# A change to a kernel

A Trainium2 kernel in Tile for eight cores. Each change is traced through the code before it is run; then its result is given, and at the end why.

## The inputs

From the reference program:

~~~python
kernel_name = 'mk_adaln_d1_jaxref_r8_41a9a2'
_drawn_inputs = setup_float32
def setup_float32(seed: int=0):
    np.random.seed(seed)
    _w = jnp.asarray
    def _L0_attn_setup():
        import jax, jax.numpy as jnp
        import numpy as np
        NUM_HEADS = 16
        key = jax.random.key(0)
        k1, k2, k3 = jax.random.split(key, 3)
        B, S, H = (2, 256, 256)
        x = jax.random.normal(k1, (B, S, H), dtype=jnp.float32)
        lim_qkv = (6.0 / (H + 3 * H)) ** 0.5
        lim_out = (6.0 / (H + H)) ** 0.5
        Wqkv = jax.random.uniform(k2, (3 * H, H), jnp.float32, -lim_qkv, lim_qkv)
        bqkv = jnp.zeros((3 * H,), jnp.float32)
        Wout = jax.random.uniform(k3, (H, H), jnp.float32, -lim_out, lim_out)
        bout = jnp.zeros((H,), jnp.float32)
        return {'x': x, 'Wqkv': Wqkv, 'bqkv': bqkv, 'Wout': Wout, 'bout': bout}
    _L0_attn_in = _L0_attn_setup()
    def _L0_ffn_setup():
        import jax, jax.numpy as jnp
        import numpy as np
        E, H, I = (8, 256, 512)
        TOP_K = 1
        B, S = (1, 256)
        key = jax.random.key(0)
        ks = jax.random.split(key, 7)
        std = 0.02
        return {'hidden_states': jax.random.normal(ks[0], (B, S, H), dtype=jnp.float32), 'router_w': jax.random.normal(ks[1], (E, H), dtype=jnp.float32) * std, 'gate_up_proj': jax.random.normal(ks[2], (E, H, 2 * I), dtype=jnp.float32) * std, 'down_proj': jax.random.normal(ks[3], (E, I, H), dtype=jnp.float32) * std, 'shared_gate_w': jax.random.normal(ks[4], (H, I), dtype=jnp.float32) * std, 'shared_up_w': jax.random.normal(ks[5], (H, I), dtype=jnp.float32) * std, 'shared_down_w': jax.random.normal(ks[6], (I, H), dtype=jnp.float32) * std}
    _L0_ffn_in = _L0_ffn_setup()
    _L0_c = _w((lambda *s: np.random.randn(*s).astype(np.float32) * 0.05)(4, 256))
    _L0_wmod = _w((lambda *s: np.random.randn(*s).astype(np.float32) * 0.05)(256, 6 * 256) * 256 ** (-0.5))
    _d = {'L0_attn_x': _L0_attn_in['x'], 'L0_attn_Wqkv': _L0_attn_in['Wqkv'], 'L0_attn_bqkv': _L0_attn_in['bqkv'], 'L0_attn_Wout': _L0_attn_in['Wout'], 'L0_attn_bout': _L0_attn_in['bout'], 'L0_ffn_router_w': _L0_ffn_in['router_w'], 'L0_ffn_gate_up_proj': _L0_ffn_in['gate_up_proj'], 'L0_ffn_down_proj': _L0_ffn_in['down_proj'], 'L0_ffn_shared_gate_w': _L0_ffn_in['shared_gate_w'], 'L0_ffn_shared_up_w': _L0_ffn_in['shared_up_w'], 'L0_ffn_shared_down_w': _L0_ffn_in['shared_down_w'], 'L0_c': _L0_c, 'L0_wmod': _L0_wmod}
    _x0 = _d['L0_attn_x']
    _d['L0_attn_x'] = jax.random.normal(jax.random.fold_in(jax.random.key(0), 1), (4, 512, 256), dtype=_x0.dtype)
    del _x0
    return _d
def setup_float32(seed=0):
    import zlib
    import numpy as np
    out = dict(_drawn_inputs(seed))
    spreads = {'L0_attn_bqkv': (0.0, 0.309), 'L0_attn_bout': (0.0, 0.332)}
    factors = {'L0_ffn_router_w': 8.0,
     'L0_ffn_gate_up_proj': 8.0,
     'L0_ffn_down_proj': 8.0,
     'L0_ffn_shared_gate_w': 8.0,
     'L0_ffn_shared_up_w': 8.0,
     'L0_ffn_shared_down_w': 8.0}
    for name, (base, spread) in spreads.items():
        noise = np.random.default_rng([zlib.crc32(name.encode()), seed]).standard_normal(out[name].shape)
        drawn = base * np.exp(spread * noise) if base else spread * noise
        out[name] = jnp.asarray(drawn.astype(out[name].dtype))
    for name, factor in factors.items():
        out[name] = (out[name] * factor).astype(out[name].dtype)
    return out
def setup_inputs():
    return {k: jnp.asarray(v).astype(jnp.bfloat16) for k, v in setup_float32(0).items()}
~~~

## The kernel

This version passes the check below. Parts that the changes do not touch are left out, as marked.

~~~python
from concourse import bass, mybir
import concourse.tile as tile
from concourse.libnrt import PhysicalAddress, get_dma_mask_from_physical, logical_to_physical_core_id
F32 = mybir.dt.float32
I32 = mybir.dt.int32
BF = mybir.dt.bfloat16
H16 = mybir.dt.float16
ACT = mybir.ActivationFunctionType
ALU = mybir.AluOpType
AX = mybir.AxisListType
ET = mybir.EngineType
SAFE_HI = 1.1420073898156842e26
SAFE_LO = 8.756510762696521e-27
def input_shard_spec():
    b = ("core_a", "core_b")
    return {
        "L0_attn_x": (b, None, None),
        "L0_c": (b, None),
    }
def kernel(tc, ins, outs):
    nc = tc.nc
    x_d = ins["L0_attn_x"]
# ... lines 23 to 35 left out
    V, A, P, G, S = nc.vector, nc.scalar, nc.tensor, nc.gpsimd, nc.sync
    import contextlib
    with contextlib.ExitStack() as st:
        cp = st.enter_context(tc.tile_pool(name="const", bufs=1))
        wp = st.enter_context(tc.tile_pool(name="work", bufs=2))
        ps = st.enter_context(tc.psum_pool(name="ps", bufs=1))
        def big(shape, dt, name):
            return ps.tile(shape, dt, tag="big", bufs=2, name=name)
        def ob(shape, dt, name):
            return ps.tile(shape, dt, tag="ob", bufs=2, name=name)
        def sm(shape, dt, name):
            return ps.tile(shape, dt, tag="sm", bufs=2, name=name)
        def T(shape, dt, name):
            return cp.tile(shape, dt, name=name)
# ... lines 50 to 55 left out
        A.dma_start(out=xt[:, 0:2], in_=xr[:, 0:2])
# ... lines 57 to 59 left out
        wq = T([128, 6, 256], BF, "wq")
# ... lines 61 to 69 left out
        xo = T([128, 2, 256], BF, "xo")
# ... lines 71 to 74 left out
        rw = T([8, 256], BF, "rw")
# ... lines 76 to 117 left out
        G.affine_select(out=idf[:], in_=idf[:], pattern=[[-1, 128]], compare_op=ALU.not_equal, fill=1.0, base=0, channel_multiplier=1)
        G.affine_select(out=mask2[:], in_=mask2[:], pattern=[[1, 2], [2, 64]], compare_op=ALU.is_ge, fill=0.0, base=0, channel_multiplier=-1)
        G.affine_select(out=Mc[:], in_=Mc[:], pattern=[[-16, 8]], compare_op=ALU.is_ge, fill=0.0, base=0, channel_multiplier=1)
        G.affine_select(out=Mc[:], in_=Mc[:], pattern=[[16, 8]], compare_op=ALU.is_ge, fill=0.0, base=15, channel_multiplier=-1)
        PN = [T([128, 16, 128], BF, "PN0"), T([128, 16, 128], BF, "PN1")]
# ... lines 123 to 126 left out
        def pool_consts():
            G.memset(Va[:, :, :, 16:17], 1.0)
            G.memset(PN[0][:, :, 0:64], 0.0)
            G.iota(iota_s[:], pattern=[[256, 8], [1, 64]], base=0, channel_multiplier=0, allow_small_or_imprecise_dtypes=True)
            for hf in range(2):
                G.iota(iota_p[hf * 64:(hf + 1) * 64, :], pattern=[[512, 4]], base=256 * hf, channel_multiplier=1, allow_small_or_imprecise_dtypes=True)
            G.iota(e256[:], pattern=[[2, 8]], base=0, channel_multiplier=0, allow_small_or_imprecise_dtypes=True)
            G.affine_select(out=tri[:], in_=tri[:], pattern=[[1, 128]], compare_op=ALU.is_gt, fill=0.0, base=0, channel_multiplier=-1)
            G.memset(PN[1][:, :, 0:64], 0.0)
        idb = T([128, 128], BF, "idb")
# ... lines 137 to 139 left out
        def keep_warm(p, n):
            for _ in range(n):
                P.matmul(p[:, 0:512], lhsT=warm[:, 0:128], rhs=warm[:], start=True, stop=True)
# ... lines 143 to 145 left out
        for k in range(2):
            P.matmul(pc[:, k:k + 1], lhsT=crow[:, 128 * k:128 * k + 128], rhs=one1[:], start=True, stop=True)
        keep_warm(pwarm, 3)
        par_p = P.partition_id() % 2
        ce = T([128, 2], F32, "ce")
        A.activation(ce[:], pc[:], ACT.Exp, scale=-1.0)
        cr = T([128, 2], F32, "cr")
        scf = T([128, 2], F32, "scf")
# ... lines 154 to 157 left out
        z1 = T([128, 4, 256], H16, "z1")
        hT = T([128, 2, 512], H16, "hT")
        def bn(t):
            V.bn_stats(st1[:, t, :], xt[:, t, :])
        def ag(t):
            V.bn_aggr(mv1[:, t, :], st1[:, t, :])
        def rstd1(hf):
            r = rs1[:, 2 * hf:2 * hf + 2]
            A.activation(r, mv1[:, 2 * hf:2 * hf + 2, 1], ACT.Ln, bias=eps[:])
        def rstd1b(hf):
            r = rs1[:, 2 * hf:2 * hf + 2]
            A.activation(r, r, ACT.Exp, scale=-0.5)
        def ln_z(hf):
            for t in (2 * hf, 2 * hf + 1):
                V.tensor_scalar(z1[:, t, :], xt[:, t, :], mv1[:, t, 0:1], rs1[:, t:t + 1], ALU.subtract, ALU.mult)
        def ln_T(hf):
            pp = []
            for k in range(2):
                p = ob([128, 256], H16, "hTp")
                for i in range(2):
                    P.transpose(p[:, i * 128:(i + 1) * 128], z1[:, 2 * hf + i, k * 128:(k + 1) * 128], idh[:])
                pp.append(p)
            return pp
        def ln_evac(hf, pp):
            sl = slice(256 * hf, 256 * hf + 256)
            V.tensor_scalar(hT[:, 0, sl], pp[0][:], mA[:, 2:3], mA[:, 0:1], ALU.mult, ALU.add)
            if hf:
                V.tensor_scalar(hT[:, 1, sl], pp[1][:], mA[:, 3:4], mA[:, 1:2], ALU.mult, ALU.add)
            else:
                A.activation(hT[:, 1, sl], pp[1][:], ACT.Identity, scale=mA[:, 3:4], bias=mA[:, 1:2])
        def modcols(base, name):
            p = sm([128, 4], F32, name + "_p")
            for i in range(4):
                for k in range(2):
                    P.matmul(p[:, i:i + 1], lhsT=wm[:, k, base + 128 * i: base + 128 * (i + 1)], rhs=schl[:, 0, k:k + 1], start=(k == 0), stop=(k == 1 and i < 2))
                if i >= 2:
                    P.matmul(p[:, i:i + 1], lhsT=ones_b[:], rhs=orow[:, 0:1], start=False, stop=True)
            m = T([128, 4], F32, name)
            A.copy(m[:], p[:])
            return m
        def wtrans(src, j0, name):
            p = sm([128, 2, 256], BF, name)
            for k in range(2):
                for j in range(2):
                    P.transpose(p[:, k, j * 128:(j + 1) * 128], src[:, j0 + j, k * 128:(k + 1) * 128], idb[:])
            return p
        bq16 = T([128, 256], H16, "bq16")
        wqkT = T([128, 2, 2, 256], H16, "wqkT")
        wvT = T([128, 2, 256], H16, "wvT")
        bn(0)
        bn(1)
        V.tensor_scalar(ce[:], ce[:], 1.0, None, ALU.add)
        ag(0)
        ag(1)
        V.reciprocal(cr[:], ce[:])
        rstd1(0)
        rstd1b(0)
        A.copy(Mh[:], Mc[:].unsqueeze(2).to_broadcast([128, 8, 128]))
        V.tensor_tensor(scf[:], pc[:], cr[:], ALU.mult)
        V.tensor_copy(schl[:, 0, :], scf[:])
        ln_z(0)
        V.tensor_tensor(schl[:, 1, :], scf[:], schl[:, 0, :], ALU.subtract)
        mA = modcols(0, "mA")
        ppa = ln_T(0)
        pq = wtrans(wq, 0, "pq")
        pk = wtrans(wq, 2, "pk")
        bn(2)
        ln_evac(0, ppa)
        V.tensor_scalar(wqkT[:, 0], pq[:], 0.25, None, ALU.mult)
        A.copy(wqkT[:, 1], pk[:])
        pxr = ob([128, 528], BF, "pxr")
        for k in range(2):
            for t in range(2):
                P.transpose(pxr[:, 256 * k + 128 * t:256 * k + 128 * t + 128], xo[:, t, k * 128:(k + 1) * 128], idb[:])
        for k in range(2):
            P.transpose(pxr[:, 512 + 8 * k:520 + 8 * k], rw[:, k * 128:(k + 1) * 128], idb[0:8, 0:8])
        xrT = T([128, 528], BF, "xrT")
        G.tensor_scalar(bq16[:], brow[:, 0:256], 0.25, None, ALU.mult)
        bn(3)
        ag(2)
        ag(3)
        pool_consts()
        mask = T([128, 64], BF, "mask")
# ... lines 241 to 243 left out
        KT = [T([128, 2, 256], H16, "KT0"), T([128, 2, 256], H16, "KT1")]
        def q_mm(hf):
            p = sm([128, 2, 128], F32, "qp")
            for g in range(2):
                for k in range(2):
                    own = hT[:, k, 256 * hf:256 * hf + 256].rearrange("p (i two) -> p two i", two=2)[:, bass.ds(par_p, 1)].rearrange("p a i -> p (a i)")
                    P.matmul(p[:, g, :], lhsT=wqkT[:, 0, k, 128 * g:128 * g + 128], rhs=own, start=(k == 0), stop=False)
                P.matmul(p[:, g, :], lhsT=bq16[:, 128 * g:128 * g + 128], rhs=ones_b[:], start=False, stop=True)
            return p
        def k_mm(hf):
            p = sm([128, 2, 256], F32, "kp")
            for g in range(2):
                for k in range(2):
                    P.matmul(p[:, g, :], lhsT=wqkT[:, 1, k, 128 * g:128 * g + 128], rhs=hT[:, k, 256 * hf:256 * hf + 256], start=(k == 0), stop=(k == 1))
            return p
        def v_mm(hf):
            p = sm([128, 2, 256], F32, "vp")
            for i in range(2):
                kb = 2 * hf + i
                for k in range(2):
                    P.matmul(p[:, i, :], lhsT=hT[:, k, kb * 128:(kb + 1) * 128], rhs=wvT[:, k, :], start=(k == 0), stop=(k == 1))
            return p
        def v_evac(hf, p):
            V.tensor_tensor(Va[:, 2 * hf:2 * hf + 2, :, 0:16], p[:].rearrange("p i (h d) -> p i h d", d=16),
                            bv[:].rearrange("p (h d) -> p h d", d=16).unsqueeze(1).to_broadcast([128, 2, 16, 16]), ALU.add)
        def q_expand(hf, g):
            V.tensor_tensor(Qm[hf][:, g], Mh[:], Qc[hf][:, g].unsqueeze(1).to_broadcast([128, 8, 128]), ALU.mult)
        PTs = {}
        def sc_mm(t, kb, g):
            p = big([128, 2, 512], F32, "s")
            kt = KT[kb // 2]
            for i in range(2):
                gg = i if g is None else g
                r = Qm[t][:, gg, :, 64:128] if g is None else Qm[t][:, gg, 4 * i:4 * i + 4, :]
                P.matmul(p[:, i, :], lhsT=kt[:, gg, (kb % 2) * 128:(kb % 2) * 128 + 128], rhs=r, start=True, stop=True)
            return p
        def exp_(t, kb, g, p):
            if g is None:
                A.activation(PN[t][:, :, 64:128], p[:].rearrange("p g (h m) -> p (g h) m", m=64), ACT.Exp)
                return
            pt = PTs[t, kb, g] = T([128, 8, 128], BF, f"PT{t}{kb}{g}")
            A.activation(pt[:], p[:].rearrange("p i (h m) -> p (i h) m", m=128), ACT.Exp)
        def mask_(t, kb, g):
            if g is None:
                v = PN[t][:, :, 64:128]
                V.tensor_tensor(v, v, mask[:].unsqueeze(1).to_broadcast([128, 16, 64]), ALU.mult)
            elif kb == 2 * t:
                v = PTs[t, kb, g][:, :, 0:64]
                V.tensor_tensor(v, v, mask[:].unsqueeze(1).to_broadcast([128, 8, 64]), ALU.mult)
# ... lines 293 to 295 left out
        def pv_mm(t, kb, g):
            hs = range(16) if g is None else range(8 * g, 8 * g + 8)
            us = U1 if t else U0
            for h in hs:
                l = PN[t][:, h, :] if g is None else PTs[t, kb, g][:, h % 8, :]
                P.matmul(O[t][:, 17 * h:17 * h + 17], lhsT=l, rhs=Va[:, kb, h, :], start=((t, kb, g) == us[0] and h == hs[0]), stop=((t, kb, g) == us[-1] and h == hs[-1]))
        sps = {}
        mg = T([128, 10], F32, "mg")
        mB, gv = mg[:, 0:4], mg[:, 4:10]
        gs = T([128, 4], F32, "gs")
        gcol = T([128, 4], F32, "gcol")
# ... lines 307 to 310 left out
        wos = T([128, 2, 256], H16, "wos")
        woT = T([128, 2, 256], H16, "woT")
        sdg = T([128, 4, 256], BF, "sdg")
        srow = T([128, 512], H16, "srow")
        wr = T([128, 2, 16], F32, "wr")
        w2 = T([128, 2, 8], F32, "w2")
        c8 = T([128, 8], F32, "c8")
        wosF = T([128, 2, 256], F32, "wosF")
        Mw = T([128, 2, 8], F32, "Mw")
        xoTf = T([128, 2, 256], F32, "xoTf")
        lgt = T([128, 2, 8], F32, "lgt")
        atTf = T([128, 2, 2, 128], F32, "atTf")
        def m_wr():
            for k in range(2):
                G.tensor_scalar(wr[:, k, 0:8], xrT[:, 512 + 8 * k:520 + 8 * k], mB[:, 2 + k:3 + k], None, ALU.mult)
                G.tensor_scalar(wr[:, k, 8:16], xrT[:, 512 + 8 * k:520 + 8 * k], mB[:, k:k + 1], None, ALU.mult)
        def m_xoT():
            for k in range(2):
                G.tensor_scalar(xoTf[:, k], xrT[:, 256 * k:256 * k + 256], gv[:, 4 + k:5 + k], None, ALU.add)
        def m_w2():
            p = sm([128, 16], F32, "pcl")
            for k in range(2):
                P.matmul(p[:], lhsT=ones_f[:], rhs=wr[:, k], start=(k == 0), stop=(k == 1))
            for k in range(2):
                V.scalar_tensor_tensor(w2[:, k], p[:, 0:8], -1.0 / 256.0, wr[:, k, 0:8], ALU.mult, ALU.add)
            V.tensor_copy(c8[:], p[:, 8:16])
        def m_M():
            p = sm([128, 2, 8], F32, "pM")
            for k in range(2):
                for j in range(2):
                    P.matmul(p[:, k], lhsT=wosF[:, j, 128 * k:128 * k + 128], rhs=w2[:, j], start=(j == 0), stop=(j == 1))
            V.tensor_copy(Mw[:], p[:])
        sbr, cbr = srow[:, 0:256], srow[:, 256:512]
        def m_gates():
            p = big([128, 10], F32, "pgm")
            for i in range(4):
                for k in range(2):
                    P.matmul(p[:, i:i + 1], lhsT=wm[:, k, 768 + 128 * i:896 + 128 * i], rhs=schl[:, 0, k:k + 1], start=(k == 0), stop=(k == 1 and i < 2))
                if i >= 2:
                    P.matmul(p[:, i:i + 1], lhsT=ones_b[:], rhs=orow[:, 0:1], start=False, stop=True)
            for j in range(4):
                base = (512, 640, 1280, 1408)[j]
                n = 0
                for a in range(2):
                    for k in range(2):
                        P.matmul(p[:, 4 + j:5 + j], lhsT=wm[:, k, base:base + 128], rhs=schl[:, a, k:k + 1], start=(n == 0), stop=(n == 3))
                        n += 1
            for j in range(2):
                P.matmul(p[:, 8 + j:9 + j], lhsT=bor[:, 128 * j:128 * j + 128], rhs=ones_b[:, 0:1], start=True, stop=True)
            return p
        def m_gates2(p):
            V.tensor_copy(mg[:], p[:])
        def m_gates3():
            G.tensor_scalar(gs[:], gv[:, 0:4], 0.0, 2.0, ALU.is_ge, ALU.mult)
            G.tensor_scalar(gs[:], gs[:], -1.0, None, ALU.add)
            G.tensor_tensor(gcol[:], gv[:, 0:4], gs[:], ALU.mult)
            G.tensor_scalar(gcol[:], gcol[:], 0.25, None, ALU.max)
            G.tensor_tensor(gcol[:], gcol[:], gs[:], ALU.mult)
            G.tensor_tensor(gv[:, 4:6], gv[:, 4:6], gcol[:, 0:2], ALU.mult)
            m_wr()
            for j in range(2):
                G.tensor_scalar(wos[:, j], wo[:, j], gcol[:, j:j + 1], None, ALU.mult)
            m_xoT()
            for j in range(2):
                G.tensor_scalar(dbo[:, j], idh[:], gv[:, 4 + j:5 + j], None, ALU.mult)
            for j in range(4):
                G.tensor_scalar(dmb[:, j], idh[:], mB[:, j:j + 1], None, ALU.mult)
            for j in range(2):
                G.tensor_scalar(dgb[:, j], idh[:], gcol[:, 2 + j:3 + j], None, ALU.mult)
        def m_gb():
            p = sm([128, 256], F32, "pgb")
            for j in range(2):
                P.matmul(p[:, 128 * j:128 * j + 128], lhsT=ones_h[:], rhs=dgb[:, j], start=True, stop=True)
            return p
        def m_gb2(p):
            A.copy(gb[:], p[:])
        def m_sdg():
            G.tensor_tensor(sdg[:], sdn[:], gb[:].unsqueeze(1).to_broadcast([128, 4, 256]), ALU.mult)
        def m_rows():
            p = sm([128, 512], F32, "prow")
            for j in range(4):
                P.matmul(p[:, 128 * j:128 * j + 128], lhsT=ones_h[:], rhs=dmb[:, j], start=True, stop=True)
            return p
        def m_wo():
            p = sm([128, 2, 256], H16, "pw")
            for k in range(2):
                for j in range(2):
                    P.transpose(p[:, k, j * 128:(j + 1) * 128], wos[:, j, k * 128:(k + 1) * 128], idh[:])
            V.tensor_copy(woT[:], p[:])
        x1 = T([128, 2, 256], F32, "x1")
        h2 = T([128, 2, 256], BF, "h2")
        h2T = T([128, 2, 256], BF, "h2T")
# ... lines 403 to 405 left out
        at = T([128, 2, 16, 16], H16, "at")
        atT = T([128, 2, 2, 128], H16, "atT")
        z2 = T([128, 2, 256], H16, "z2")
        h2a = T([128, 2, 256], H16, "h2a")
        mv = T([128, 2, 2], F32, "mv")
        s2 = T([128, 2, 6], F32, "s2")
        rs = T([128, 2], F32, "rs")
        pst = {}
        def p_norm(t):
            o = O[t][:, 0:272].rearrange("p (h d) -> p h d", d=17)
            V.reciprocal(rcp[:, t], o[:, :, 16])
            V.tensor_tensor(at[:, t], o[:, :, 0:16], rcp[:, t].unsqueeze(2).to_broadcast([128, 16, 16]), ALU.mult)
        def p_tr(t, pool):
            pt = pool([128, 2, 128], H16, "atTp")
            for k in range(2):
                P.transpose(pt[:, k, :], at[:, t].rearrange("p h d -> p (h d)")[:, k * 128:(k + 1) * 128], idh[:])
            V.tensor_copy(atT[:, t], pt[:])
            A.copy(atTf[:, t], pt[:])
        def p_res(t, pool):
            px = pool([128, 256], F32, "px")
            pst["px", t] = px
            P.matmul(px[:], lhsT=idb[:], rhs=xo[:, t, :], start=True, stop=False)
            for j in range(2):
                P.matmul(px[:, 128 * j:128 * j + 128], lhsT=ones_h[:], rhs=dbo[:, j], start=False, stop=False)
        def p_out(t):
            px = pst["px", t]
            for k in range(2):
                P.matmul(px[:], lhsT=atT[:, t, k, :], rhs=woT[:, k, :], start=False, stop=(k == 1))
        def p_st(t):
            V.bn_stats(s2[:, t], pst["px", t][:])
            V.bn_aggr(mv[:, t], s2[:, t])
        def p_rs(t):
            A.activation(rs[:, t:t + 1], mv[:, t, 1:2], ACT.Ln, bias=eps[:])
            A.activation(rs[:, t:t + 1], rs[:, t:t + 1], ACT.Exp, scale=-0.5)
        def p_z2(t):
            px = pst["px", t]
            V.tensor_scalar(z2[:, t], px[:], mv[:, t, 0:1], rs[:, t:t + 1], ALU.subtract, ALU.mult)
        def p_h2(t):
            p_h2a(t)
            V.tensor_tensor(h2[:, t, :], h2a[:, t], sbr, ALU.add)
        def p_h2a(t):
            V.tensor_tensor(h2a[:, t], z2[:, t], cbr, ALU.mult)
        def p_x1(t):
            A.copy(x1[:, t, :], pst["px", t][:])
        def p_hT(t, pool):
            p = pool([128, 2, 128], BF, "h2Tp")
            for k in range(2):
                P.transpose(p[:, k, :], h2[:, t, k * 128:(k + 1) * 128], idb[:])
            A.copy(h2T[:, :, t * 128:(t + 1) * 128], p[:])
        def p_lg(t):
            pl = sm([128, 8], F32, "pl")
            pst["pl", t] = pl
            for k in range(2):
                P.matmul(pl[:], lhsT=xoTf[:, k, t * 128:(t + 1) * 128], rhs=w2[:, k, :], start=(k == 0), stop=False)
            for k in range(2):
                P.matmul(pl[:], lhsT=atTf[:, t, k, :], rhs=Mw[:, k, :], start=False, stop=(k == 1))
        def p_logit(t):
            V.scalar_tensor_tensor(lgt[:, t], pst["pl", t][:], rs[:, t:t + 1], c8[:], ALU.mult, ALU.add)
        def p_max(t):
            V.tensor_reduce(lgm[:, t:t + 1], lgt[:, t], AX.X, ALU.max)
        def p_oh(t):
            V.tensor_scalar(oh[:, t, :], lgt[:, t], lgm[:, t:t + 1], None, ALU.is_ge)
        sid = T([128, 2], F32, "sid")
        srk = T([128, 2, 8], F32, "srk")
        sc = T([128, 2], F32, "sc")
        D = T([128, 2, 512], BF, "D")
        sidb = T([128, 2, 128], H16, "sidb")
        def rank(t):
            p = sm([128, 8], F32, "pcs")
            if t:
                P.matmul(p[:], lhsT=ones_b[:], rhs=oh[:, 0, :], start=True, stop=False)
            P.matmul(p[:], lhsT=ones_h[:], rhs=e256[:], start=(t == 0), stop=False)
            P.matmul(p[:], lhsT=tri[:], rhs=oh[:, t, :], start=False, stop=True)
            V.scalar_tensor_tensor(srk[:, t], p[:], 0.0, oh[:, t], ALU.add, ALU.mult, accum_out=sid[:, t:t + 1])
        def score(t):
            A.activation(sc[:, t:t + 1], lgm[:, t:t + 1], ACT.Tanh, scale=0.5)
        def score2(t):
            V.tensor_scalar(sc[:, t:t + 1], sc[:, t:t + 1], 0.5, 0.5, ALU.mult, ALU.add)
        def mkD(t):
            V.tensor_scalar(D[:, t, :], iota_s[:].rearrange("p e r -> p (e r)"), sid[:, t:t + 1], sc[:, t:t + 1], ALU.is_equal, ALU.mult)
        O = [ob([128, 512], F32, "O0"), ob([128, 512], F32, "O1")]
        qp = q_mm(0)
        kp = k_mm(0)
        rstd1(1)
        A.copy(Qc[0][:, 0], qp[:, 0])
        rstd1b(1)
        A.copy(Qc[0][:, 1], qp[:, 1])
        A.copy(KT[0][:], kp[:])
        A.copy(xrT[:], pxr[:])
        q_expand(0, 0)
        sps[0] = sc_mm(*units[0])
        exp_(*units[0], sps[0])
        ln_z(1)
        ppb = ln_T(1)
        gp = m_gates()
        q_expand(0, 1)
        ln_evac(1, ppb)
        m_gates2(gp)
        sps[1] = sc_mm(*units[1])
        qp1 = q_mm(1)
        V.tensor_copy(Qc[1][:], qp1[:])
        keep = {}
        def ex(u):
            exp_(*units[u], sps[u])
        def sc_(u):
            sps[u] = sc_mm(*units[u])
        def pv_(u):
            pv_mm(*units[u])
        def mk(u):
            mask_(*units[u])
        m_gates3()
        sc_(2)
        pv = wtrans(wq, 4, "pv")
        q_expand(1, 0)
        mk(0)
        q_expand(1, 1)
        V.tensor_copy(wvT[:], pv[:])
        kp = k_mm(1)
        ex(1)
        sc_(3)
        V.tensor_copy(KT[1][:], kp[:])
        mk(1)
        vp = v_mm(0)
        ex(2)
        sc_(4)
        v_evac(0, vp)
        ex(3)
        sc_(5)
        mk(2)
        pv_(0)
        pv_(1)
        vp = v_mm(1)
        ex(4)
        sc_(6)
        pv_(2)
        p_norm(0)
        v_evac(1, vp)
        pv_(3)
        m_wo()
        m_w2()
        ex(5)
        sc_(7)
        mk(5)
        p_tr(0, sm)
        pv_(4)
        ex(6)
        sc_(8)
        mk(6)
        pv_(5)
        p_res(0, ob)
        p_out(0)
        p_st(0)
        ex(7)
        sc_(9)
        mk(7)
        pv_(6)
        V.tensor_copy(wosF[:], wos[:])
        m_M()
        ex(8)
        pv_(7)
        pr = m_rows()
        ex(9)
        p_rs(0)
        p_lg(0)
        pv_(8)
        A.copy(srow[:], pr[:])
        pv_(9)
        pg = big([128, 4, 256], F32, "pg")
        pu = big([128, 4, 256], F32, "pu")
        def sh_gu(w, p, t, fs=range(4)):
            sl = slice(t * 128, (t + 1) * 128)
            for f in fs:
                for k in range(2):
                    P.matmul(p[:, f, sl], lhsT=sgu[:, k, w, f * 128:(f + 1) * 128], rhs=h2T[:, k, sl], start=(k == 0), stop=(k == 1))
        sact = T([128, 4, 256], BF, "sact")
        sil = T([128, 4, 256], BF, "sil")
        xs = T([128, 2, 512], BF, "xs")
        wsc = T([128, 1], F32, "wsc")
# ... lines 584 to 589 left out
        G.tensor_scalar(fa[:], rc32, SAFE_LO, None, ALU.is_ge)
        G.tensor_scalar(fc[:], rc32, SAFE_HI, None, ALU.is_le)
        G.tensor_tensor(fa[:], fa[:], fc[:], ALU.mult)
        G.tensor_scalar(fb[:, 0:32], fa[:], -1.0, 1.0, ALU.mult, ALU.add)
        p_logit(0)
        p_z2(0)
        p_res(1, ob)
        p_tr(1, sm)
        p_max(0)
        p_h2a(0)
        A.activation(wsc[:], lgm[:, 0:1], ACT.Exp, scale=-1.0)
        p_oh(0)
        p_out(1)
        V.tensor_tensor(h2[:, 0, :], h2a[:, 0], sbr, ALU.add)
        p_hT(0, sm)
        p_st(1)
        p_rs(1)
        A.preload_act_table_set("silu_and_others")
        rank(0)
        p_lg(1)
        V.tensor_scalar(wsc[:], wsc[:], 1.0, None, ALU.add)
        sh_gu(0, pg, 0)
        sh_gu(1, pu, 0)
        V.reciprocal(sc[:, 0:1], wsc[:])
        mkD(0)
        p_logit(1)
        p_z2(1)
        p_max(1)
        p_h2a(1)
        p_oh(1)
        V.tensor_tensor(h2[:, 1, :], h2a[:, 1], sbr, ALU.add)
        p_x1(0)
        score(1)
        rank(1)
        p_hT(1, sm)
        score2(1)
        mkD(1)
        p_x1(1)
        gbp = m_gb()
        pxs = [ob([128, 512], F32, "pxs0"), ob([128, 512], F32, "pxs1")]
        for t in range(2):
            for k in range(2):
                P.matmul(pxs[k][:], lhsT=h2[:, t, k * 128:(k + 1) * 128], rhs=D[:, t, :], start=(t == 0), stop=(t == 1))
            if t == 0:
                sh_gu(0, pg, 1)
        sh_gu(1, pu, 1)
        for t in range(2):
            sl_ = slice(128 * t, 128 * t + 128)
            A.activation(sil[:, :, sl_], pg[:, :, sl_], ACT.Silu)
        V.tensor_tensor(sact[:, :, 0:128], sil[:, :, 0:128], pu[:, :, 0:128], ALU.mult)
        for c in range(2):
            V.tensor_copy(xs[:, 0, 256 * c:256 * c + 256], pxs[0][:, 256 * c:256 * c + 256])
            A.copy(xs[:, 1, 256 * c:256 * c + 256], pxs[1][:, 256 * c:256 * c + 256])
        V.tensor_copy(fi[:], sid[:])
        V.tensor_tensor(sact[:, :, 128:256], sil[:, :, 128:256], pu[:, :, 128:256], ALU.mult)
        V.tensor_scalar(fi[:], fi[:], 192, None, ALU.bitwise_and)
        V.tensor_copy(sidb[:], sid[:].unsqueeze(2).to_broadcast([128, 2, 128]))
        V.tensor_copy(fb[:, 32:34], fi[:])
        m_gb2(gbp)
        srf = T([128, 256], F32, "srf")
        DT = T([128, 4, 256], BF, "DT")
        def mkDT(pr_):
            G.tensor_scalar(DT[:, pr_, :], srf[:], iota_p[:, pr_:pr_ + 1], None, ALU.is_equal)
        Y = [ob([128, 256], F32, "Y0"), ob([128, 256], F32, "Y1")]
        act = T([128, 8, 4, 64], BF, "act")
        ysb = T([128, 4, 256], BF, "ysb")
        def ex_gu(pr_):
            p = big([128, 2, 8, 64], F32, "eg")
            for i in range(2):
                e = 2 * pr_ + i
                for f in range(8):
                    for k in range(2):
                        P.matmul(p[:, i, f, :], lhsT=gu[:, e, k, f * 128:(f + 1) * 128], rhs=xs[:, k, 64 * e:64 * e + 64], start=(k == 0), stop=(k == 1))
            sl = wp.tile([128, 2, 4, 64], BF, name="sl")
            n = 2 if pr_ == 3 else 1
            for i in range(n):
                A.activation(sl[:, i:i + 3 - n], p[:, i:i + 3 - n, 0:4, :], ACT.Silu)
            for i in range(n):
                V.tensor_tensor(act[:, 2 * pr_ + i:2 * pr_ + i + 3 - n], sl[:, i:i + 3 - n], p[:, i:i + 3 - n, 4:8, :], ALU.mult)
        def ex_dn(pr_):
            py = sm([128, 256], F32, "py")
            for i in range(2):
                e = 2 * pr_ + i
                for f in range(4):
                    P.matmul(py[64 * i:64 * i + 64, :], lhsT=act[:, e, f, :], rhs=dn[:, e, f, :], start=(f == 0), stop=(f == 3), tile_position=(0, 64 * i))
            V.tensor_tensor(ysb[:, pr_, :], py[:], gb[:], ALU.mult)
        def ex_sc(pr_):
            for t in range(2):
                ex_sc1(pr_, t)
        def ex_sc1(pr_, t):
            P.matmul(Y[t][:], lhsT=DT[:, pr_, t * 128:(t + 1) * 128], rhs=ysb[:, pr_, :], start=False, stop=(pr_ == 3))
        ex_gu(0)
        psr = sm([128, 2, 128], F32, "psr")
        for t in range(2):
            P.matmul(psr[:, t, :], lhsT=sidb[:, t, :], rhs=idh[:], start=True, stop=True)
        A.copy(srf[:], psr[:].rearrange("p t i -> p (t i)"))
        pfl = sm([1, 34], F32, "pfl")
        P.matmul(pfl[:], lhsT=ones_b[:, 0:1], rhs=fb[:], start=True, stop=True)
        ffl = T([1, 1], F32, "ffl")
        flag_t = T([1, 1], I32, "flag_t")
        m_sdg()
        for pr_ in range(4):
            mkDT(pr_)
        ex_gu(1)
        for t in range(2):
            for f in range(4):
                P.matmul(Y[t][:], lhsT=sact[:, f, t * 128:(t + 1) * 128], rhs=sdg[:, f, :], start=(f == 0), stop=False)
        V.tensor_reduce(ffl[:], pfl[:], AX.X, ALU.add)
        ex_gu(2)
        V.tensor_copy(flag_t[:], ffl[:])
        ex_dn(0)
        ex_dn(1)
        flag = nc.values_load(flag_t[:], min_val=0, max_val=1 << 20, skip_runtime_bounds_check_because="a count")
        ex_gu(3)
        ex_sc(0)
        ex_sc(1)
# ... lines 706 to 710 left out
        def slow():
# ... lines 712 to 720 left out
            for t in range(2):
                for h in range(16):
                    g = h // 8
                    p = big([128, 512], F32, "ss")
                    for kb in range(2):
                        P.matmul(p[:, 256 * kb:256 * kb + 256], lhsT=Qm[t][:, g, h % 8, :], rhs=KT[kb][:, g, :], start=True, stop=True)
                    V.tensor_tensor(sm_s[:], p[:], mneg[:, t, bass.ds(par_v, 1), :].rearrange("p a k -> p (a k)"), ALU.add)
                    V.tensor_reduce(sm_m[:], sm_s[:], AX.X, ALU.max)
                    V.tensor_scalar(sm_m[:], sm_m[:], -1.0, None, ALU.mult)
                    A.activation(sm_p[:], sm_s[:], ACT.Exp, bias=sm_m[:])
                    pt = sm([128, 4, 128], BF, "st")
                    for kb in range(4):
                        P.transpose(pt[:, kb, :], sm_p[:, 128 * kb:128 * kb + 128], idb[:])
                    V.tensor_copy(sm_t[:], pt[:])
                    po = sm([128, 17], F32, "so")
                    for kb in range(4):
                        P.matmul(po[:], lhsT=sm_t[:, kb, :], rhs=Va[:, kb, h, :], start=(kb == 0), stop=(kb == 3))
                    V.reciprocal(sm_r[:], po[:, 16:17])
                    V.tensor_scalar(at[:, t, h, :], po[:, 0:16], sm_r[:], None, ALU.mult)
            for t in range(2):
                p_tr(t, sm)
                p_res(t, big)
                p_out(t)
                p_st(t)
                p_rs(t)
                p_lg(t)
                p_logit(t)
                p_max(t)
                p_oh(t)
                p_z2(t)
                p_h2(t)
                p_x1(t)
                p_hT(t, sm)
                score(t)
                score2(t)
# ... lines 756 to 761 left out
            for e in range(9):
                if e < 8:
                    px_ = sm([128, 2, 256], F32, "dpx")
                    for t in range(2):
                        V.tensor_scalar(de[:], oh[:, t, :], sc[:, t:t + 1], None, ALU.mult)
                        V.tensor_scalar(dg[:], idf[:], de[:, e:e + 1], None, ALU.mult)
                        for k in range(2):
                            P.matmul(px_[:, k, 128 * t:128 * t + 128], lhsT=h2[:, t, k * 128:(k + 1) * 128], rhs=dg[:], start=True, stop=True)
                    V.tensor_copy(dx[:], px_[:])
                x_, wd = (dx, dn[:, e]) if e < 8 else (h2T, sdn[:])
                ph = [big([128, 4, 256], F32, "dpg"), big([128, 4, 256], F32, "dpu")]
                for w in range(2):
                    for f in range(4):
                        for k in range(2):
                            wl = gu[:, e, k, 512 * w + 128 * f:512 * w + 128 * f + 128] if e < 8 else sgu[:, k, w, 128 * f:128 * f + 128]
                            P.matmul(ph[w][:, f, :], lhsT=wl, rhs=x_[:, k, :], start=(k == 0), stop=(k == 1))
                A.activation(ds_[:], ph[0][:], ACT.Silu)
# ... lines 779 to 796 left out
                def phys(lg):
                    return logical_to_physical_core_id(lg, arm.node_id_4, trn_type="TRN2")
# ... lines 799 to 812 left out
~~~

## The check

Each version is built for the chip and then run in the instruction-level simulator with its race detector on. The run must end, and the outputs must be finite and agree with the reference within bounds. A version can fail by a data race, a semaphore race, a deadlock, NaN or inf, wrong values, a read of memory that it has not written, or a refusal by the build. The simulator fills memory that was never written with NaN and refuses most reads of bytes that still belong to an earlier tile. Tile gives a tile its slot at its first write; tiles of one tag take their slots in the order in which the code first writes them, while other ready work may be reordered; a deadlock over slots is found when the kernel is built.

## Change 1, to the kernel above

~~~diff
--- before.py
+++ after.py
@@ -181,10 +181,7 @@
         def ln_evac(hf, pp):
             sl = slice(256 * hf, 256 * hf + 256)
             V.tensor_scalar(hT[:, 0, sl], pp[0][:], mA[:, 2:3], mA[:, 0:1], ALU.mult, ALU.add)
-            if hf:
-                V.tensor_scalar(hT[:, 1, sl], pp[1][:], mA[:, 3:4], mA[:, 1:2], ALU.mult, ALU.add)
-            else:
-                A.activation(hT[:, 1, sl], pp[1][:], ACT.Identity, scale=mA[:, 3:4], bias=mA[:, 1:2])
+            A.activation(hT[:, 1, sl], pp[1][:], ACT.Identity, scale=mA[:, 3:4], bias=mA[:, 1:2])
         def modcols(base, name):
             p = sm([128, 4], F32, name + "_p")
             for i in range(4):
@@ -225,13 +222,6 @@
         ln_evac(0, ppa)
         V.tensor_scalar(wqkT[:, 0], pq[:], 0.25, None, ALU.mult)
         A.copy(wqkT[:, 1], pk[:])
-        pxr = ob([128, 528], BF, "pxr")
-        for k in range(2):
-            for t in range(2):
-                P.transpose(pxr[:, 256 * k + 128 * t:256 * k + 128 * t + 128], xo[:, t, k * 128:(k + 1) * 128], idb[:])
-        for k in range(2):
-            P.transpose(pxr[:, 512 + 8 * k:520 + 8 * k], rw[:, k * 128:(k + 1) * 128], idb[0:8, 0:8])
-        xrT = T([128, 528], BF, "xrT")
         G.tensor_scalar(bq16[:], brow[:, 0:256], 0.25, None, ALU.mult)
         bn(3)
         ag(2)
@@ -320,13 +310,23 @@
         xoTf = T([128, 2, 256], F32, "xoTf")
         lgt = T([128, 2, 8], F32, "lgt")
         atTf = T([128, 2, 2, 128], F32, "atTf")
+        rwT = T([128, 2, 8], F32, "rwT")
+        def m_rw():
+            p = sm([128, 2, 8], BF, "pr")
+            for k in range(2):
+                P.transpose(p[:, k, :], rw[:, k * 128:(k + 1) * 128], idb[0:8, 0:8])
+            V.tensor_copy(rwT[:], p[:])
         def m_wr():
             for k in range(2):
-                G.tensor_scalar(wr[:, k, 0:8], xrT[:, 512 + 8 * k:520 + 8 * k], mB[:, 2 + k:3 + k], None, ALU.mult)
-                G.tensor_scalar(wr[:, k, 8:16], xrT[:, 512 + 8 * k:520 + 8 * k], mB[:, k:k + 1], None, ALU.mult)
+                G.tensor_scalar(wr[:, k, 0:8], rwT[:, k], mB[:, 2 + k:3 + k], None, ALU.mult)
+                G.tensor_scalar(wr[:, k, 8:16], rwT[:, k], mB[:, k:k + 1], None, ALU.mult)
         def m_xoT():
-            for k in range(2):
-                G.tensor_scalar(xoTf[:, k], xrT[:, 256 * k:256 * k + 256], gv[:, 4 + k:5 + k], None, ALU.add)
+            p = sm([128, 2, 256], BF, "pxr")
+            for k in range(2):
+                for t in range(2):
+                    P.transpose(p[:, k, 128 * t:128 * t + 128], xo[:, t, k * 128:(k + 1) * 128], idb[:])
+            for k in range(2):
+                V.tensor_scalar(xoTf[:, k], p[:, k], gv[:, 4 + k:5 + k], None, ALU.add)
         def m_w2():
             p = sm([128, 16], F32, "pcl")
             for k in range(2):
@@ -359,7 +359,7 @@
                 P.matmul(p[:, 8 + j:9 + j], lhsT=bor[:, 128 * j:128 * j + 128], rhs=ones_b[:, 0:1], start=True, stop=True)
             return p
         def m_gates2(p):
-            V.tensor_copy(mg[:], p[:])
+            A.copy(mg[:], p[:])
         def m_gates3():
             G.tensor_scalar(gs[:], gv[:, 0:4], 0.0, 2.0, ALU.is_ge, ALU.mult)
             G.tensor_scalar(gs[:], gs[:], -1.0, None, ALU.add)
@@ -367,10 +367,9 @@
             G.tensor_scalar(gcol[:], gcol[:], 0.25, None, ALU.max)
             G.tensor_tensor(gcol[:], gcol[:], gs[:], ALU.mult)
             G.tensor_tensor(gv[:, 4:6], gv[:, 4:6], gcol[:, 0:2], ALU.mult)
-            m_wr()
             for j in range(2):
                 G.tensor_scalar(wos[:, j], wo[:, j], gcol[:, j:j + 1], None, ALU.mult)
-            m_xoT()
+            m_wr()
             for j in range(2):
                 G.tensor_scalar(dbo[:, j], idh[:], gv[:, 4 + j:5 + j], None, ALU.mult)
             for j in range(4):
@@ -420,47 +419,52 @@
             for k in range(2):
                 P.transpose(pt[:, k, :], at[:, t].rearrange("p h d -> p (h d)")[:, k * 128:(k + 1) * 128], idh[:])
             V.tensor_copy(atT[:, t], pt[:])
-            A.copy(atTf[:, t], pt[:])
-        def p_res(t, pool):
-            px = pool([128, 256], F32, "px")
+            if t:
+                A.copy(atTf[:, t], pt[:])
+            else:
+                G.tensor_copy(atTf[:, t], atT[:, t])
+        def p_res(t, px, first=True):
             pst["px", t] = px
-            P.matmul(px[:], lhsT=idb[:], rhs=xo[:, t, :], start=True, stop=False)
+            P.matmul(px, lhsT=idb[:], rhs=xo[:, t, :], start=first, stop=False)
             for j in range(2):
                 P.matmul(px[:, 128 * j:128 * j + 128], lhsT=ones_h[:], rhs=dbo[:, j], start=False, stop=False)
         def p_out(t):
             px = pst["px", t]
             for k in range(2):
-                P.matmul(px[:], lhsT=atT[:, t, k, :], rhs=woT[:, k, :], start=False, stop=(k == 1))
+                P.matmul(px, lhsT=atT[:, t, k, :], rhs=woT[:, k, :], start=False, stop=(k == 1))
         def p_st(t):
-            V.bn_stats(s2[:, t], pst["px", t][:])
+            V.bn_stats(s2[:, t], pst["px", t])
             V.bn_aggr(mv[:, t], s2[:, t])
         def p_rs(t):
             A.activation(rs[:, t:t + 1], mv[:, t, 1:2], ACT.Ln, bias=eps[:])
             A.activation(rs[:, t:t + 1], rs[:, t:t + 1], ACT.Exp, scale=-0.5)
         def p_z2(t):
             px = pst["px", t]
-            V.tensor_scalar(z2[:, t], px[:], mv[:, t, 0:1], rs[:, t:t + 1], ALU.subtract, ALU.mult)
+            V.tensor_scalar(z2[:, t], px, mv[:, t, 0:1], rs[:, t:t + 1], ALU.subtract, ALU.mult)
         def p_h2(t):
             p_h2a(t)
             V.tensor_tensor(h2[:, t, :], h2a[:, t], sbr, ALU.add)
         def p_h2a(t):
             V.tensor_tensor(h2a[:, t], z2[:, t], cbr, ALU.mult)
         def p_x1(t):
-            A.copy(x1[:, t, :], pst["px", t][:])
+            A.copy(x1[:, t, :], pst["px", t])
         def p_hT(t, pool):
             p = pool([128, 2, 128], BF, "h2Tp")
             for k in range(2):
                 P.transpose(p[:, k, :], h2[:, t, k * 128:(k + 1) * 128], idb[:])
             A.copy(h2T[:, :, t * 128:(t + 1) * 128], p[:])
         def p_lg(t):
-            pl = sm([128, 8], F32, "pl")
+            p_lgx(t, sm([128, 8], F32, "pl")[:], True)
+            p_lga(t)
+        def p_lgx(t, pl, first):
             pst["pl", t] = pl
             for k in range(2):
-                P.matmul(pl[:], lhsT=xoTf[:, k, t * 128:(t + 1) * 128], rhs=w2[:, k, :], start=(k == 0), stop=False)
-            for k in range(2):
-                P.matmul(pl[:], lhsT=atTf[:, t, k, :], rhs=Mw[:, k, :], start=False, stop=(k == 1))
+                P.matmul(pl, lhsT=xoTf[:, k, t * 128:(t + 1) * 128], rhs=w2[:, k, :], start=(first and k == 0), stop=False)
+        def p_lga(t):
+            for k in range(2):
+                P.matmul(pst["pl", t], lhsT=atTf[:, t, k, :], rhs=Mw[:, k, :], start=False, stop=(k == 1))
         def p_logit(t):
-            V.scalar_tensor_tensor(lgt[:, t], pst["pl", t][:], rs[:, t:t + 1], c8[:], ALU.mult, ALU.add)
+            V.scalar_tensor_tensor(lgt[:, t], pst["pl", t], rs[:, t:t + 1], c8[:], ALU.mult, ALU.add)
         def p_max(t):
             V.tensor_reduce(lgm[:, t:t + 1], lgt[:, t], AX.X, ALU.max)
         def p_oh(t):
@@ -491,16 +495,15 @@
         rstd1b(1)
         A.copy(Qc[0][:, 1], qp[:, 1])
         A.copy(KT[0][:], kp[:])
-        A.copy(xrT[:], pxr[:])
         q_expand(0, 0)
+        gp = m_gates()
+        m_gates2(gp)
         sps[0] = sc_mm(*units[0])
         exp_(*units[0], sps[0])
         ln_z(1)
         ppb = ln_T(1)
-        gp = m_gates()
         q_expand(0, 1)
         ln_evac(1, ppb)
-        m_gates2(gp)
         sps[1] = sc_mm(*units[1])
         qp1 = q_mm(1)
         V.tensor_copy(Qc[1][:], qp1[:])
@@ -513,63 +516,71 @@
             pv_mm(*units[u])
         def mk(u):
             mask_(*units[u])
+        m_rw()
         m_gates3()
+        q_expand(1, 0)
         sc_(2)
-        pv = wtrans(wq, 4, "pv")
-        q_expand(1, 0)
-        mk(0)
+        kp = k_mm(1)
         q_expand(1, 1)
-        V.tensor_copy(wvT[:], pv[:])
-        kp = k_mm(1)
         ex(1)
         sc_(3)
         V.tensor_copy(KT[1][:], kp[:])
-        mk(1)
-        vp = v_mm(0)
+        pv = wtrans(wq, 4, "pv")
+        V.tensor_copy(wvT[:], pv[:])
+        mk(0)
         ex(2)
         sc_(4)
+        vp = v_mm(0)
+        mk(1)
         v_evac(0, vp)
         ex(3)
         sc_(5)
         mk(2)
         pv_(0)
         pv_(1)
-        vp = v_mm(1)
         ex(4)
         sc_(6)
+        vp = v_mm(1)
         pv_(2)
         p_norm(0)
         v_evac(1, vp)
         pv_(3)
-        m_wo()
-        m_w2()
         ex(5)
         sc_(7)
+        m_wo()
         mk(5)
         p_tr(0, sm)
         pv_(4)
         ex(6)
         sc_(8)
         mk(6)
+        px = ob([128, 2, 256], F32, "px")
+        pst["px", 0], pst["px", 1] = px[:, 0], px[:, 1]
+        p_res(0, px[:, 0])
+        p_out(0)
         pv_(5)
-        p_res(0, ob)
-        p_out(0)
         p_st(0)
+        m_w2()
         ex(7)
         sc_(9)
         mk(7)
         pv_(6)
+        m_xoT()
         V.tensor_copy(wosF[:], wos[:])
+        ex(8)
         m_M()
-        ex(8)
         pv_(7)
         pr = m_rows()
+        p_lg(0)
         ex(9)
         p_rs(0)
-        p_lg(0)
         pv_(8)
         A.copy(srow[:], pr[:])
+        gbp = m_gb()
+        m_gb2(gbp)
+        p_res(1, px[:, 1])
         pv_(9)
+        p_lgx(1, O[1][:, 288:296], True)
         pg = big([128, 4, 256], F32, "pg")
         pu = big([128, 4, 256], F32, "pu")
         def sh_gu(w, p, t, fs=range(4)):
@@ -593,7 +604,6 @@
         G.tensor_scalar(fb[:, 0:32], fa[:], -1.0, 1.0, ALU.mult, ALU.add)
         p_logit(0)
         p_z2(0)
-        p_res(1, ob)
         p_tr(1, sm)
         p_max(0)
         p_h2a(0)
@@ -601,12 +611,13 @@
         p_oh(0)
         p_out(1)
         V.tensor_tensor(h2[:, 0, :], h2a[:, 0], sbr, ALU.add)
+        p_x1(0)
         p_hT(0, sm)
         p_st(1)
         p_rs(1)
         A.preload_act_table_set("silu_and_others")
+        p_lga(1)
         rank(0)
-        p_lg(1)
         V.tensor_scalar(wsc[:], wsc[:], 1.0, None, ALU.add)
         sh_gu(0, pg, 0)
         sh_gu(1, pu, 0)
@@ -618,14 +629,12 @@
         p_h2a(1)
         p_oh(1)
         V.tensor_tensor(h2[:, 1, :], h2a[:, 1], sbr, ALU.add)
-        p_x1(0)
         score(1)
         rank(1)
         p_hT(1, sm)
         score2(1)
         mkD(1)
         p_x1(1)
-        gbp = m_gb()
         pxs = [ob([128, 512], F32, "pxs0"), ob([128, 512], F32, "pxs1")]
         for t in range(2):
             for k in range(2):
@@ -636,16 +645,14 @@
         for t in range(2):
             sl_ = slice(128 * t, 128 * t + 128)
             A.activation(sil[:, :, sl_], pg[:, :, sl_], ACT.Silu)
-        V.tensor_tensor(sact[:, :, 0:128], sil[:, :, 0:128], pu[:, :, 0:128], ALU.mult)
         for c in range(2):
             V.tensor_copy(xs[:, 0, 256 * c:256 * c + 256], pxs[0][:, 256 * c:256 * c + 256])
             A.copy(xs[:, 1, 256 * c:256 * c + 256], pxs[1][:, 256 * c:256 * c + 256])
         V.tensor_copy(fi[:], sid[:])
-        V.tensor_tensor(sact[:, :, 128:256], sil[:, :, 128:256], pu[:, :, 128:256], ALU.mult)
+        V.tensor_tensor(sact[:], sil[:], pu[:], ALU.mult)
         V.tensor_scalar(fi[:], fi[:], 192, None, ALU.bitwise_and)
         V.tensor_copy(sidb[:], sid[:].unsqueeze(2).to_broadcast([128, 2, 128]))
         V.tensor_copy(fb[:, 32:34], fi[:])
-        m_gb2(gbp)
         srf = T([128, 256], F32, "srf")
         DT = T([128, 4, 256], BF, "DT")
         def mkDT(pr_):
@@ -687,6 +694,7 @@
         P.matmul(pfl[:], lhsT=ones_b[:, 0:1], rhs=fb[:], start=True, stop=True)
         ffl = T([1, 1], F32, "ffl")
         flag_t = T([1, 1], I32, "flag_t")
+        V.tensor_reduce(ffl[:], pfl[:], AX.X, ALU.add)
         m_sdg()
         for pr_ in range(4):
             mkDT(pr_)
@@ -694,9 +702,8 @@
         for t in range(2):
             for f in range(4):
                 P.matmul(Y[t][:], lhsT=sact[:, f, t * 128:(t + 1) * 128], rhs=sdg[:, f, :], start=(f == 0), stop=False)
-        V.tensor_reduce(ffl[:], pfl[:], AX.X, ALU.add)
+        V.tensor_copy(flag_t[:], ffl[:])
         ex_gu(2)
-        V.tensor_copy(flag_t[:], ffl[:])
         ex_dn(0)
         ex_dn(1)
         flag = nc.values_load(flag_t[:], min_val=0, max_val=1 << 20, skip_runtime_bounds_check_because="a count")
@@ -739,7 +746,7 @@
                     V.tensor_scalar(at[:, t, h, :], po[:, 0:16], sm_r[:], None, ALU.mult)
             for t in range(2):
                 p_tr(t, sm)
-                p_res(t, big)
+                p_res(t, big([128, 256], F32, "spx")[:])
                 p_out(t)
                 p_st(t)
                 p_rs(t)
~~~

### Trace

1. The diff in order.
 - `ln_evac`: the `hT[:, 1, ...]` half always on ScalarE.
 - `pxr`/`xrT` block (tag "ob") removed.
 - New `rwT` and `m_rw` ("sm" tile "pr"); `m_wr` reads `rwT`; `m_xoT` transposes into an "sm" tile and evacuates on V.
 - `m_gates2` on A; `m_wr` after `wos` in `m_gates3`; `m_xoT` leaves it.
 - `p_tr`: for t=0, `atTf` is copied by G from `atT`.
 - `p_res` takes an AP; `p_lg` splits into `p_lgx` and `p_lga`.
 - Schedule: `m_gates` earlier; many calls moved; one "ob" tile `px` [128,2,256] for both halves; `p_lgx(1)` writes `O[1][:, 288:296]`; `m_gb` earlier.
 - Tail: `p_x1(0)` earlier, one `sact` multiply, `ffl`/`flag_t` earlier, `slow` passes `big(...)[:]`.

2. `ln_evac` and `m_gates2`. ScalarE may read PSUM. `mA` and `mg` are SBUF F32, and Identity takes pointer scale and bias, as hf=0 used them. `pp[0]` and `pp[1]` are separate "ob" tiles, hence separate banks, so V and A read apart. Operands are legal.

3. `rwT`. Who writes it before G reads? `m_rw()` is called just before `m_gates3()` and ends with `V.tensor_copy(rwT[:], p[:])`. The transposes are [8,128] to [128,8], BF in and BF out, with `idb[0:8, 0:8]`; eight columns is an even, word-aligned run, so the Trainium skill's pairing rule for 2-byte transposes places each element correctly. `m_wr` then needs `mB`, written by `m_gates2`, which now runs earlier still.

4. `m_xoT`. The tile is 2*256*2 = 1024 bytes. `xoTf` is written after `pv_(6)`. Its first reader is `p_lg(0)`, printed after `pr = m_rows()`. `gv[:, 4:6]` was scaled in `m_gates3`. The PSUM read is by V, which is allowed (G would not be). No printed use of `xrT` remains.

5. Moved producers and consumers.
 - `woT`: `m_wo()` after `sc_(7)`, `p_out(0)` after `mk(6)`.
 - `w2`, `c8`: `m_w2()` after `p_st(0)`, before `m_M`, `p_lg(0)` and `p_logit(0)`.
 - `Mw`: `m_M()` before `p_lg(0)`.
 - `wvT` is copied before `v_mm(0)`; `v_evac(0)` precedes `pv_(0)`, and `v_evac(1)` precedes `pv_(5)`.
 - `mk(0)`, `mk(1)`, `mk(2)` all precede `pv_(0)`.
 - `KT[1]` is copied before `sc_(4)` and `sc_(5)`; `Qm[1]` is expanded before `sc_(3)`.
 - `gb` is written by `m_gb2` before `m_sdg` and `ex_dn`.
 - `atTf[:, 0]` comes from `atT`, H16 to F32 inside SBUF, which G may do; the values equal those in `pt`, which is itself H16.
 Every read has its writer above it.

6. "sm" slots, two of them: does each new tile wait only on a release printed earlier? From mA_p to py, first writes run mA_p, pq, pk, qp, kp, qp1, pr, kp1, pv, vp0, vp1, pw, atTp0, pcl, pxr, pM, prow, pl0, pgb, atTp1, h2Tp0, pcs0, pcs1, h2Tp1, psr, pfl, py.
 - pr needs kp: `A.copy(KT[0][:], kp[:])` above. kp1 needs qp1: `Qc[1]` copied above. pv needs pr: `rwT` copied. vp0 needs kp1: `KT[1]` copied above.
 - vp1 needs pv, pw needs vp0, atTp0 needs vp1: all evacuated above.
 - pcl needs pw; pxr needs atTp0 (one V reader now); pM needs pcl; prow needs pxr; pl0 needs pM.
 - pgb needs prow: `A.copy(srow[:], pr[:])` stands directly above `gbp = m_gb()`.
 - atTp1 and h2Tp0 need pgb and pl0: `m_gb2(gbp)` and `p_logit(0)` both precede `p_tr(1, sm)`. pcs0 needs atTp1: both copies are inside `p_tr`.
 - pcs1 needs h2Tp0, h2Tp1 needs pcs0, psr needs pcs1, pfl needs h2Tp1; py0 needs psr (`srf` copy), and py1 needs pfl, whose `V.tensor_reduce` moved up.
 No release lies below its waiter.

7. "big" slots. The order is now pgm, s0, s1, s2 and on. s1 needs pgm: `m_gates2(gp)` precedes. s2 needs s0: `exp_(*units[0], ...)` above. Each `sc_(n)` for n = 3 to 9 follows `ex(n-2)`. pg needs s8, pu needs s9: `ex(8)` and `ex(9)` are above. eg0 waits for pg (`sil`), eg1 for pu (the single `sact` multiply), both above `ex_gu`.

8. "ob" slots. First writes are hTp x2, hTp x2, O0, O1, px, pxs0, pxs1, Y0, Y1. px takes O0's slot after `p_norm(0)`, printed well above `p_res(0, px[:, 0])`. pxs0 and pxs1 need both px and O1 free: px's last reader is `p_x1(1)`, O1's last reader is now `p_logit(1)`, both above the `pxs` matmuls. The longer life of O1 therefore holds up nothing that its release depends on. px is 2*256*4 = 2048 bytes, exactly one bank.

9. The shared px bank. `p_res(1, px[:, 1])` has `start=True`, which clears the written bits of the whole bank. Does that break px[:, 0]? Its last accumulation is `p_out(0)`, k=1, issued before `pv_(5)`; `p_res(1)` comes after `pv_(8)`. Only bits are cleared, not data, by the Trainium skill's PSUM page, so `p_z2(0)` and `p_x1(0)` still read the sums. Afterwards `p_res(1)` sets bits on columns 256:512, and the `dbo` matmuls and `p_out(1)` accumulate there with no other start in that bank. V and A reads of px[:, 0] against PE writes of px[:, 1] share a bank, but within one tile, where Tile serialises same-bank pairs of different engines.

10. `p_lgx(1, O[1][:, 288:296], True)`. O1 holds 512 columns and the heads use 17*16 = 272, so 288:296 is free. The start with k=0 clears the bits of O1's bank. `pv_(9)` is the last accumulation into columns 0:272 and precedes it; TensorE instructions of one bank within a tensor keep queue order, and matmuls complete in program order. A `p_lgx` placed ahead of `pv_(9)` would turn the later sums into overwrites, but that order is kept by the same-bank tracking. k=1 adds; `p_lga(1)` adds twice with `start=False` on set bits; `p_logit(1)` then reads eight written columns. The call normalising t=1 is not printed (lines left out), but reading 0:272 after the clear returns unchanged data.

11. AP handling. `pst["px", t]` and `pst["pl", t]` are now always APs: `px[:, 0]`, `big(...)[:]`, `sm(...)[:]`, `O[1][:, 288:296]`. Every consumer dropped its `[:]`. `slow` (partly left out) calls `p_lg`, which combines both parts with a fresh "sm" tile. No stale O1 slice survives there, since `p_lg` rebinds `pst["pl", t]`.

12. Tail. `fb[:, 32:34]` is still written before `pfl`; `flag_t` is copied before `values_load`. `sact[:]` takes one PSUM and one SBUF input. SBUF shrinks: 1056 bytes of `xrT` go, 64 of `rwT` come.

13. Weighing. No fault was found. The riskiest new access is the start matmul in O1's bank, closed by its place after `pv_(9)`; the second is the start on px[:, 1], closed by `p_out(0)` being complete and by a start clearing bits only. The forecast is a pass, with leftover doubt about the scheduler's freedom around those two starts.

Verdict before the run: it passes the check (chance of passing: 87 in 100).

### Result

The version passed the check.

## Why change 1 passed

A near version read memory that it had not written, or went out of bounds:

~~~text
concourse.bass_interp.WorkerFailure: Worker process crashed during simulation: 1 (exit code 1), 2 (exit code 1), 3 (exit code 1), 4 (exit code 1), 5 (exit code 1), 6 (exit code 1), 7 (exit code 1), 8 (exit code 1)
Worker 1 raised RuntimeError: Attempt to read data for sbuf tensor rwT_301 (id: 79) accessed memory that's uninitialized
(The other workers' errors are in this exception's `raised`, and on stderr.)
~~~

From that version to this one:

~~~diff
--- before.py
+++ after.py
@@ -517,4 +517,5 @@
         def mk(u):
             mask_(*units[u])
+        m_rw()
         m_gates3()
         q_expand(1, 0)
@@ -531,5 +532,4 @@
         sc_(4)
         vp = v_mm(0)
-        m_rw()
         mk(1)
         v_evac(0, vp)
@@ -540,5 +540,4 @@
         pv_(1)
         ex(4)
-        m_gates3()
         sc_(6)
         vp = v_mm(1)
@@ -573,7 +572,5 @@
         pv_(7)
         pr = m_rows()
-        p_lgx(0, O[1][:, 288:296], False)
-        p_lgx(1, O[1][:, 296:304], False)
-        p_lga(0)
+        p_lg(0)
         ex(9)
         p_rs(0)
@@ -582,6 +579,7 @@
         gbp = m_gb()
         m_gb2(gbp)
-        p_res(1, px[:, 1], False)
+        p_res(1, px[:, 1])
         pv_(9)
+        p_lgx(1, O[1][:, 288:296], True)
         pg = big([128, 4, 256], F32, "pg")
         pu = big([128, 4, 256], F32, "pu")
~~~

The easiest break is `rwT`, the buffer that replaces the removed `xrT` columns. `m_gates3()` calls `m_wr()`, whose first Pool operation reads `rwT[:, k]`. The only writer is `V.tensor_copy(rwT[:], p[:])` inside `m_rw()`. Here `m_rw()` stands directly above `m_gates3()`, so the read depends on that copy and Tile makes Pool wait for it.

In the near version that call was missing from this place. The early `m_gates3()` was already there, `m_rw()` came only after `vp = v_mm(0)`, and a second `m_gates3()` followed `ex(4)`. The early call therefore read `rwT` with no write traced before it. The message names that tensor, `rwT_301`, as uninitialized; the reading instruction is not named, but `m_wr()` is the only printed reader of `rwT`, and its early call is the only one above `m_rw()`. The later pair could not repair the early read.

The deciding rule comes from the message and the stated check: a Pool `tensor_scalar`'s read of SBUF bytes never written is refused. Tile orders a read after writes already traced and does not make it wait for a later one.

The two new `start=True` uses also hold. `p_res(1, px[:, 1])` follows `p_out(0)`, and `p_lgx(1, O[1][:, 288:296], True)` follows `pv_(9)`; the PSUM skill page says a start clears bits, not data.

On a chip. No chip run of this version is shown, and a pass in the simulator leaves that open.

The trace in hindsight. The forecast was right. Step 3 decided it: it named `V.tensor_copy(rwT[:], p[:])` in `m_rw()` as the writer standing above `m_gates3()`, and the near version's message shows what that order prevents. Step 10 credits same-bank tracking with keeping `p_lgx(1, ...)` behind `pv_(9)`: between two TensorE accesses to one bank within a tensor Tile gives queue order only, and matmuls complete in program order. In the recounted slot waits of steps 6 to 8 every release stands above its waiter, and the 272 head columns, the 2048-byte `px` bank and the 1056 and 64 bytes all agree with the code. Step 13 ranked the `start=True` in O1's bank above `rwT` as the riskiest access; the passing run settles that doubt for the simulator only. Step 10 rested on the unprinted call that normalises t=1, and step 5 on the left-out `units` list.

To carry over. When a change replaces a buffer and moves or duplicates calls of helpers, list every call that reads the new buffer and check that its writer is called above the first of them, including reads nested inside another helper.
